# A change to a kernel

A Trainium2 kernel in raw Bass. Each change is traced through the code before it is run; then its result is given, and at the end why.

## The inputs

From the reference program:

~~~python
kernel_name = 'mk_perceiver_d4_seqx_r4_ac1f24'
~~~

The reference program's inputs, by name, type and shape:

~~~text
x: float32 [16, 64, 256]
ctx_768: float32 [16, 1024, 192]
mask_BxS2_bk0: bool [16, 1024]
L0_xattn_Wq: float32 [256, 256]
L0_xattn_Wk: float32 [256, 192]
L0_xattn_Wv: float32 [256, 192]
L0_xattn_Wo: float32 [256, 256]
L0_attn_ln_w: float32 [256]
L0_attn_ln_b: float32 [256]
L0_attn_in_proj_w: float32 [1288, 256]
L0_attn_conv_w: float32 [768, 4]
L0_attn_conv_b: float32 [768]
L0_attn_dt_bias: float32 [8]
L0_attn_A_log: float32 [8]
L0_attn_D: float32 [8]
L0_attn_norm_w: float32 [512]
L0_attn_out_proj_w: float32 [256, 512]
L0_ffn_gate_w: float32 [8, 256]
L0_ffn_up_w: float32 [8, 256, 256]
L0_ffn_up_b: float32 [8, 256]
L0_ffn_down_w: float32 [8, 256, 256]
L0_ffn_down_b: float32 [8, 256]
L0_ffn_sh_up_w: float32 [256, 256]
L0_ffn_sh_up_b: float32 [256]
L0_ffn_sh_down_w: float32 [256, 256]
L0_ffn_sh_down_b: float32 [256]
L1_xattn_Wq: float32 [256, 512]
L1_xattn_Wk: float32 [192, 512]
L1_xattn_Wv: float32 [192, 512]
L1_xattn_Wo: float32 [512, 256]
L1_xattn_bo: float32 [256]
L1_attn_norm_w: float32 [256]
L1_attn_in_proj_w: float32 [1024, 256]
L1_attn_in_proj_b: float32 [1024]
L1_attn_conv_w: float32 [512, 512, 4]
L1_attn_conv_b: float32 [512]
L1_attn_out_proj_w: float32 [256, 512]
L1_attn_out_proj_b: float32 [256]
L1_attn_A_log: float32 [512, 16]
L1_attn_D_param: float32 [512]
L1_attn_dt: float32 [512]
L1_attn_B_param: float32 [512, 16]
L1_attn_C_param: float32 [512, 16]
L1_ffn_gate_w: float32 [8, 256]
L1_ffn_w1: float32 [8, 256, 1024]
L1_ffn_b1: float32 [8, 1024]
L1_ffn_w2: float32 [8, 1024, 256]
L1_ffn_b2: float32 [8, 256]
L2_xattn_Wq: float32 [256, 512]
L2_xattn_Wk: float32 [192, 512]
L2_xattn_Wv: float32 [192, 512]
L2_xattn_Wo: float32 [512, 256]
L2_xattn_bo: float32 [256]
L2_attn_in_proj_w: float32 [1024, 256]
L2_attn_conv_w: float32 [512, 1, 4]
L2_attn_conv_b: float32 [512]
L2_attn_x_proj_w: float32 [48, 512]
L2_attn_dt_proj_w: float32 [512, 16]
L2_attn_dt_proj_b: float32 [512]
L2_attn_A_log: float32 [512, 16]
L2_attn_D: float32 [512]
L2_attn_norm_w: float32 [512]
L2_attn_out_proj_w: float32 [256, 512]
L2_ffn_gate_w: float32 [8, 256]
L2_ffn_correction_bias: float32 [8]
L2_ffn_Wg: float32 [8, 256, 128]
L2_ffn_Wu: float32 [8, 256, 128]
L2_ffn_Wd: float32 [8, 128, 256]
L2_ffn_Wg_s: float32 [256, 128]
L2_ffn_Wu_s: float32 [256, 128]
L2_ffn_Wd_s: float32 [128, 256]
L3_xattn_ln_x_g: float32 [192]
L3_xattn_ln_x_b: float32 [192]
L3_xattn_ln_l_g: float32 [256]
L3_xattn_ln_l_b: float32 [256]
L3_xattn_qn_g: float32 [64]
L3_xattn_kn_g: float32 [64]
L3_xattn_Wq: float32 [256, 256]
L3_xattn_Wkv: float32 [512, 192]
L3_xattn_Wlkv: float32 [512, 256]
L3_xattn_Wo: float32 [256, 256]
L3_xattn_bo: float32 [256]
L3_attn_Wq: float32 [256, 256]
L3_attn_Wk: float32 [256, 256]
L3_attn_Wv: float32 [256, 256]
L3_attn_Wo: float32 [256, 256]
L3_ffn_wg: float32 [256, 8]
L3_ffn_w1: float32 [8, 256, 1024]
L3_ffn_b1: float32 [8, 1024]
L3_ffn_w2: float32 [8, 1024, 256]
L3_ffn_b2: float32 [8, 256]
~~~

## The kernel

This version passes the check below. Parts that the changes do not touch are left out, as marked.

~~~python
from contextlib import ExitStack, contextmanager
import numpy as np
import concourse.bass as bass
from concourse import mybir
ALU = mybir.AluOpType
ACT = mybir.ActivationFunctionType
AX = mybir.AxisListType
F32 = mybir.dt.float32
F32R = mybir.dt.float32r
P = 128
B, T, D = 16, 64, 256
N = B * T
S, DC = 1024, 192
CD = D // P
HALF = 512
SEMS = 40
class Core:
    def __init__(self, nc, dram, ctx):
        self.nc, self.dram = nc, dram
        sb = lambda name, shape: ctx.enter_context(nc.sbuf_tensor(name, shape, F32))
# ... lines 21 to 24 left out
        self.ident = sb("ident", [P, P])
# ... lines 26 to 29 left out
    def stage(self, name, *signals):
        nc = self.nc
        self.count += 1
        tag = f"{name}{self.count}_"
        with ExitStack() as ctx:
            def sb(n, shape, dt=F32):
                return ctx.enter_context(nc.sbuf_tensor(tag + n, shape, dt))
            def ps(n, shape, dt=F32):
                return ctx.enter_context(nc.psum_tensor(tag + n, shape, dt))
            assert len(signals) <= SEMS
            yield (sb, ps, *self.sem_pool[:len(signals)])
        if signals:
            nums = [s.num for s in self.sem_pool[:len(signals)]]
            assert nums == list(range(nums[0], nums[0] + len(nums)))
            nc.all_engine_barrier(sems_to_clear=range(nums[0], nums[-1] + 1))
# ... lines 45 to 64 left out
def layernorm(k, src, dst, eps, affine=None, centre=True, width=CD):
    nc = k.nc
    with k.stage("ln", "mean_ready", "centred", "squared", "var_ready", "shifted", "rooted",
# ... lines 68 to 76 left out
        with nc.Block() as block:
# ... lines 78 to 103 left out
            def _(dve):
# ... lines 105 to 119 left out
                for q, (n, c) in enumerate(items):
                    at = bass.ts(n, HALF)
# ... lines 122 to 134 left out
def context_attention(k, name, heads, scale, bias):
# ... lines 136 to 138 left out
    NC = HALF // P
    HQ = heads * T
    NJ = HQ // P
    NK = S // P
    W = per * T
    KR = DC - P
    with ExitStack() as ctx:
        keep = lambda n, shape: ctx.enter_context(nc.sbuf_tensor(f"{name}_{n}", shape, F32))
        qT = keep("qT", [P, NC, N])
        oT = keep("oT", [P, NC, N])
        wkT = keep("wkT", [P, NC, 2 * P])
        wv = keep("wv", [P, 2, HALF])
        wo = keep("wo", [P, NC, D])
        bo = keep("bo", [P, CD])
        with nc.sbuf_tensor(name + "_wq", [P, CD, HALF], F32) as wq:
# ... lines 154 to 158 left out
        with k.stage("att", "ctx0_landed", "ctx1_landed", "q_zero", "q_blocked", "split_step", "split_ready",
# ... lines 160 to 164 left out
            landed = (ctx0_landed, ctx1_landed)
# ... lines 166 to 170 left out
            qblk = sb("qblk", [P, 2, NC, W])
# ... lines 172 to 190 left out
            with nc.Block() as block:
# ... lines 192 to 240 left out
                def _(pe):
                    def scores(b, s, j):
# ... lines 243 to 248 left out
                        for n in range(2):
                            to, at = sc[:, j % 2, bass.ts(n, HALF)], bass.ts(n, HALF)
# ... lines 251 to 328 left out
                def _(dve):
                    def row_max(b, j):
                        dve.wait_ge(scored, b * NJ + (j + 1))
                        dve.tensor_reduce(nmax[:, j:j + 1], sc[:, j % 2, :], AX.X, ALU.max,
                                          negate=True).then_inc(maxed, 1)
# ... lines 334 to 363 left out
        add_projection(k, oT, wo, NC, bias=bo if bias else None)
E = 8
NT = N // P
# ... lines 367 to 382 left out
def gate(k, name, combT, top, softmax, eps, factor=1.0, grouped=False, capacity=None):
    nc = k.nc
    comb_dram = k.comb
    with k.stage("gate", "landed", "logits_ready", "scores_in", "scores_out", "counted", "valued", "comb_ready",
# ... lines 387 to 393 left out
        bias = sb("bias", [P, E])
# ... lines 395 to 401 left out
        mask = sb("mask", [P, 2, NT, E])
# ... lines 403 to 516 left out
def experts(k, name, hidden, func, gated, up_bias, down_bias, shared, gate_args):
# ... lines 518 to 524 left out
    with nc.sbuf_tensor(f"{name}_combT", [E, N], F32) as combT:
        gate(k, name, combT, **gate_args)
        with k.stage("moe", "landed0", "landed1", "shared_landed", "up_done", "activated", "scaled",
# ... lines 528 to 530 left out
            landed = (landed0, landed1)
# ... lines 532 to 546 left out
            with nc.Block() as block:
# ... lines 548 to 609 left out
                def _(act):
                    act.sem_inc(scaled, R)
                    def run(items, first, arrive):
                        for q, (s, j) in enumerate(items):
# ... lines 614 to 616 left out
                            act.activation(h[:, q % R, :], up_ps[:, q % R, 0, :], func,
                                           bias=bu[:, s, j // 2:j // 2 + 1] if up_bias else 0.0
# ... lines 619 to 689 left out
def add_projection(k, src, weights, chunks_in, more=None, bias=None):
# ... lines 691 to 748 left out
def state_space_duality(k):
    nc = k.nc
    H, DI = 8, 512
    IC = DI // P
    layernorm_src = k.xT
    with ExitStack() as ctx:
# ... lines 755 to 764 left out
        bar = keep("bar", [P, P])
# ... lines 766 to 778 left out
        with nc.sbuf_tensor("ssd_raw", [P, 6, N], F32) as raw:
# ... lines 780 to 801 left out
        with k.stage("ssd", "tile_in", "grams", "cums", "cols_ready", "x_turned", "cols_taken", "diffed", "masked",
# ... lines 803 to 814 left out
            with nc.Block() as block:
# ... lines 816 to 827 left out
                def _(pe):
                    def before(t, s):
# ... lines 830 to 832 left out
                        pe.transpose(g_ps[:, s, P + H:P + 2 * H], din[:, s, 0, :],
                                     k.ident[0:H, 0:H]).then_inc(cols_ready, 1)
# ... lines 835 to 855 left out
                def _(act):
                    with act.Fori(0, NT // 2) as i:
                        for s in range(2):
                            act.wait_ge(masked, i * 2 + (s + 1))
                            act.activation(dec[:, s], dec[:, s], ACT.Exp).then_inc(decayed, 1)
                @block.vector
                def _(dve):
                    dve.sem_inc(diffed, 1)
                    def before(t, s):
# ... lines 865 to 875 left out
                        dve.tensor_tensor(dec[:, s], dec[:, s], over(bar[:], 1, H), ALU.add).then_inc(masked, 1)
# ... lines 877 to 892 left out
        add_projection(k, y, wout, IC, more=k.xn)
def long_convolution(k):
    nc = k.nc
    DI, NS = 512, 16
    IC = DI // P
    PAD = 3
    with ExitStack() as ctx:
# ... lines 900 to 920 left out
        with k.stage("kern", "act_in", "act_out", "step") as (sb, ps, act_in, act_out, step):
# ... lines 922 to 926 left out
            with nc.Block() as block:
                @block.scalar
                def _(act):
# ... lines 930 to 935 left out
                    for c in range(IC):
                        act.activation(e[:, c], e[:, c], ACT.Exp).then_inc(act_out, 1)
# ... lines 938 to 962 left out
        with nc.sbuf_tensor("lc_pad", [P, IC, B * (T + PAD)], F32) as pad:
            padded = pad[:].rearrange("p c (b t) -> p c b t", t=T + PAD)
            with nc.sbuf_tensor("lc_u", [P, CD, N], F32) as u:
# ... lines 966 to 976 left out
            with k.stage("fullconv", "ready", "taken") as (sb, ps, ready, taken):
                bank = ps("bank", [P, 4, HALF])
                items = [(m, n) for m in range(IC) for n in range(2)]
                with nc.Block() as block:
                    @block.tensor
                    def _(pe):
                        for q, (m, n) in enumerate(items):
# ... lines 984 to 990 left out
                            mm.then_inc(ready, 1)
                    @block.scalar
                    def _(act):
                        for q, (m, n) in enumerate(items):
                            act.wait_ge(ready, q + 1)
                            act.activation(xs[:, m, bass.ts(n, HALF)], bank[:, q % 4, :], ACT.Silu,
                                           bias=cvb[:, m:m + 1]).then_inc(taken, 1)
        with nc.sbuf_tensor("lc_y", [P, IC, N], F32) as y:
# ... lines 999 to 1013 left out
def softplus(k, v, parts, rows=P):
    nc = k.nc
    with k.stage("softplus", "absed", "exped", "shifted", "logged", "topped", "lost") as (
# ... lines 1017 to 1019 left out
        with nc.Block() as block:
            @block.scalar
            def _(act):
                for c in range(parts):
                    act.wait_ge(absed, c + 1)
                    act.activation(e[:, c, :], e[:, c, :], ACT.Exp, scale=-1.0).then_inc(exped, 1)
# ... lines 1026 to 1029 left out
            def _(dve):
# ... lines 1031 to 1039 left out
                for c in range(parts):
                    dve.wait_ge(exped, c + 1)
# ... lines 1042 to 1054 left out
def selective_scan(k):
    nc = k.nc
    DI, NS = 512, 16
    IC = DI // P
    HB = B // 2
    nm, d = "L2_attn_", k.dram
    with ExitStack() as ctx:
# ... lines 1062 to 1069 left out
        with ExitStack() as early:
# ... lines 1071 to 1090 left out
            with k.stage("bc", "stored") as (sb, ps, stored):
                with nc.Block() as block:
                    @block.sync
                    def _(sp):
                        sp.dma_start(k.bc, xd[NS:3 * NS, 0, :]).then_inc(stored, 16)
                        sp.wait_ge(stored, 16)
            project(k, xd[0:NS], wdt, 1, IC,
                    lambda act, m, n, bank: act.activation(delta[:, m, bass.ts(n, HALF)], bank, ACT.Identity,
                                                           bias=dtb[:, m:m + 1]))
        softplus(k, delta, IC)
        y = keep("y", [P, IC, N])
        with k.stage("scan", "rows_landed", "a_ready", "in_taken", "decay_out", "decay_ready", "drive_ready",
# ... lines 1103 to 1118 left out
            with nc.Block() as block:
# ... lines 1120 to 1129 left out
                def _(act):
                    act.activation(av[:], alog[:], ACT.Exp).then_inc(a_exped, 1)
# ... lines 1132 to 1158 left out
                def _(dve):
                    dve.sem_inc(scanned, RING)
                    dve.sem_inc(summed, RING)
                    dve.sem_inc(read_out, RING)
# ... lines 1163 to 1165 left out
                    for g in range(2):
                        dve.wait_ge(rows_landed, (g + 1) * 2 * NS * 16)
                        with dve.Fori(0, IC) as c:
# ... lines 1169 to 1173 left out
                            dve.tensor_copy(ac[:], av[:, bass.ds(c * NS, NS)]).then_inc(in_taken, 1)
# ... lines 1175 to 1215 left out
def correlation_attention(k):
    nc = k.nc
    heads, dk, slot = 16, 16, 32
    per, IC = P // slot, HALF // P
    nm, d = "L3_attn_", k.dram
    with ExitStack() as ctx:
        keep = lambda n, shape: ctx.enter_context(nc.sbuf_tensor(f"corr_{n}", shape, F32))
        wqk = keep("wqk", [P, CD, 2 * HALF])
        wv = keep("wv", [P, CD, HALF])
# ... lines 1225 to 1227 left out
        oT = keep("oT", [P, IC, N])
# ... lines 1229 to 1241 left out
        with k.stage("qk", "ready", "squared", "var_ready", "copied", "added") as (
# ... lines 1243 to 1247 left out
            with nc.Block() as block:
                @block.tensor
                def _(pe):
                    for q in range(len(items) + 1):
                        if q < len(items):
# ... lines 1253 to 1258 left out
                            mm.then_inc(ready, 1)
# ... lines 1260 to 1266 left out
                def _(act):
                    for q, (m, n) in enumerate(items):
                        act.wait_ge(ready, q + 1)
# ... lines 1270 to 1280 left out
        with k.stage("corr", "zeroed", "batch_in", "v_ready", "v_taken", "scored", "shifted", "exped", "normed",
# ... lines 1282 to 1284 left out
            W = per * T
            xb = sb("xb", [P, 2, CD, 2, T])
            qblk = sb("qblk", [P, 2, IC, W])
            vb = sb("vb", [P, 2, HALF])
            sm = sb("sm", [P, 2, 2 * IC, T])
            row = sb("row", [P, 2, 3, 2 * IC])
            pT = sb("pT", [P, IC, P])
            s_ps = ps("s_ps", [P, 2, 2 * IC, T])
# ... lines 1293 to 1295 left out
            with nc.Block() as block:
                @block.gpsimd
                def _(pool):
                    pool.memset(qblk[:], 0.0).then_inc(zeroed, 1)
                    pool.wait_ge(zeroed, 1)
                    def take(b, s):
                        if not (isinstance(b, int) and b == 0):
                            pool.wait_ge(batch_in, b * (per + 1))
                        pool.tensor_copy(xb[:, s], over(k.xn[:, :, bass.ds(b * T, T)], 2, 2)).then_inc(batch_in, 1)
                        pool.wait_ge(batch_in, b * (per + 1) + 1)
                        for g in range(per):
                            r = slice(g * slot, (g + 1) * slot)
                            pool.tensor_copy(qblk[r, s, :, bass.ts(g, T)],
                                             qk[r, 0:IC, bass.ds(b * T, T)]).then_inc(batch_in, 1)
                    take(0, 0)
                    take(1, 1)
                    with pool.Fori(1, B // 2) as i:
                        for s in range(2):
                            pool.wait_ge(scored, i * 2 + (s - 1))
                            take(i * 2 + s, s)
                @block.tensor
                def _(pe):
                    def before(b, s):
                        pe.wait_ge(batch_in, (b + 1) * (per + 1))
# ... lines 1320 to 1326 left out
                        mm.then_inc(scored, 1)
                    def after(b, s):
                        pe.wait_ge(normed, b + 1)
# ... lines 1330 to 1332 left out
                        mm.then_inc(turned, 1)
# ... lines 1334 to 1340 left out
                        mm.then_inc(mixed, 1)
# ... lines 1342 to 1347 left out
                def _(act):
                    act.sem_inc(v_taken, 1)
                    act.sem_inc(out_taken, 1)
                    with act.Fori(0, B // 2) as i:
# ... lines 1352 to 1355 left out
                        for s in range(2):
                            b = i * 2 + s
                            act.wait_ge(shifted, b + 1)
                            act.activation(sm[:, s], sm[:, s], ACT.Exp, scale=1.0 / dk).then_inc(exped, 1)
                        for s in range(2):
                            b = i * 2 + s
                            act.wait_ge(mixed, b + 1)
# ... lines 1363 to 1367 left out
                def _(dve):
                    def norm(b, s, base):
                        dve.wait_ge(exped, b + 1)
                        dve.tensor_reduce(row[:, s, 1, :], sm[:, s], AX.X, ALU.add).then_inc(step, 1)
# ... lines 1372 to 1374 left out
                        dve.tensor_tensor(sm[:, s], sm[:, s], over(row[:, s, 2, :], 2, T),
                                          ALU.mult).then_inc(normed, 1)
                    with dve.Fori(0, B // 2) as i:
                        for s in range(2):
                            dve.wait_ge(scored, i * 2 + (s + 1))
                            dve.tensor_reduce(row[:, s, 0, :], s_ps[:, s], AX.X, ALU.max).then_inc(step, 1)
                            dve.wait_ge(step, i * 6 + (s + 1))
                            dve.tensor_tensor(sm[:, s], s_ps[:, s], over(row[:, s, 0, :], 2, T),
# ... lines 1383 to 1385 left out
                        for s in range(2):
                            dve.wait_ge(turned, i * 2 + (s + 1))
                            dve.tensor_copy(pT[:], t_ps[:]).then_inc(turned_v, 1)
        add_projection(k, oT, wo, IC)
def masked_cross_attention(k):
    nc = k.nc
    heads, dk = 4, 64
    IC = heads * dk // P
    NK = S // P
    KEYS = S + T
    KR = DC - P
    nm, d = "L3_xattn_", k.dram
    with ExitStack() as ctx:
        keep = lambda n, shape: ctx.enter_context(nc.sbuf_tensor(f"mx_{n}", shape, F32))
        wq = keep("wq", [P, CD, IC * P])
        wl = keep("wl", [P, CD, 2 * IC * P])
        wc = keep("wc", [P, 3, 2 * IC * P])
# ... lines 1403 to 1408 stand in the diff
        lnx = keep("lnx", [P, 2, 3])
        qg = keep("qg", [P, 2])
        pair = keep("pair", [P, P])
        lat = keep("lat", [P, CD, N])
        qT = keep("qT", [P, IC, N])
        oT = keep("oT", [P, IC, N])
# ... lines 1415 to 1436 stand in the diff
                sb, ps, spread, bias_ready, scaled, sums_ready, centred, split, step):
            bB = sb("bB", [P, 2, P])
            b_ps = ps("b_ps", [P, 2 * IC * P])
            s_ps = ps("s_ps", [P, 2 * IC * P])
            with nc.Block() as block:
                @block.tensor
                def _(pe):
# ... lines 1444 to 1448 left out
                    for c in range(2):
                        mm = pe.matmul(s_ps[:], k.ones[:], wc[:, c, :], start=c == 0, stop=c == 1)
                    mm.then_inc(sums_ready, 1)
                @block.vector
                def _(dve):
# ... lines 1454 to 1461 left out
                    dve.tensor_copy(bkb[:], b_ps[:, 0:IC * P])
                    dve.wait_ge(sums_ready, 1)
# ... lines 1464 to 1468 left out
                    for c in range(2):
                        dve.tensor_copy(wv[:, c, :], wc[:, c, IC * P:2 * IC * P]).then_inc(split, 1)
                    for c in range(2):
                        dve.tensor_copy(wkH[:, c, :], wc[:, 2 * c, 0:IC * P]).then_inc(split, 1)
# ... lines 1473 to 1476 left out
                    dve.tensor_copy(wv[KR:KR + 1, 1, :], b_ps[KR:KR + 1, IC * P:2 * IC * P])
# ... lines 1478 to 1480 left out
        project(k, lat, wq, CD, IC, lambda act, m, n, bank: act.copy(qT[:, m, bass.ts(n, HALF)], bank))
        with k.stage("qnorm", "squared", "summed", "shifted", "rooted", "step") as (
# ... lines 1483 to 1485 left out
            with nc.Block() as block:
                @block.scalar
                def _(act):
                    act.activation(sq[:], qT[:], ACT.Square).then_inc(squared, 1)
# ... lines 1490 to 1499 left out
                @block.vector
                def _(dve):
                    link = Chain(dve, step)
                    dve.wait_ge(rooted, 1)
# ... lines 1504 to 1512 stand in the diff
    KW = IC * P
    NK = S // P
    KEYS = S + T
    KR = DC - P
    G = NK // 2
    KUSES = G + 1
# ... lines 1519 to 1534 stand in the diff
        cL = sb("cL", [P, 2, S], F32R)
# ... lines 1536 to 1542 stand in the diff
        mv = sb("mv", [P, NK, 2])
        rs = sb("rs", [P, 2, NK])
        kv = sb("kv", [P, NK + 1, KW])
        sq = sb("sq", [P, NK + 1, KW])
        rn = sb("rn", [P, NK + 1, heads])
        keysT = sb("keysT", [P, 2, IC, KEYS])
        vl = sb("vl", [P, 2, KW])
        sm = sb("sm", [P, IC, (NK + 1) * P])
        pT = sb("pT", [P, IC, NK + 1, P])
        col = sb("col", [P, 3, IC])
# ... lines 1553 to 1556 left out
        s_ps = ps("s_ps", [P, 3, HALF])
# ... lines 1558 to 1560 left out
        def every_batch(eng, step_of):
            with eng.Fori(0, B // 2 - 1) as i:
                step_of(i, 0, 2)
                step_of(i, 1, 2)
            step_of(B // 2 - 1, 0, 1)
            step_of(B // 2 - 1, 1, 0)
# ... lines 1567 to 1570 left out
        with nc.Block() as block:
            @block.sync
            def _(sp):
                def load_t(b):
                    sp.dma_start(cT[:, 0, :], d["ctxT"][b, 0:P, :]).then_inc(t_landed, 16)
                    for g in range(2):
# ... lines 1577 to 1588 stand in the diff
                load_n(1)
                with sp.Fori(1, B // 2) as i:
                    for s in range(2):
                        b = i * 2 + s
                        sp.wait_ge(split_ready, b)
# ... lines 1594 to 1601 stand in the diff
                pool.memset(kv[:], 1.0).then_inc(set_up, 1)
                pool.memset(pT[:], 0.0).then_inc(set_up, 1)
                pool.memset(vl[:], 0.0).then_inc(set_up, 1)
                pool.memset(mixT[:], 0.0).then_inc(set_up, 1)
                pool.memset(xs[:], 1.0).then_inc(set_up, 1)
                pool.memset(sm[:], 0.0).then_inc(set_up, 1)
# ... lines 1608 to 1619 stand in the diff
                                       ).then_inc(xs_ready, 1)
                    pool.wait_ge(xs_ready, b + 1)
                def split(b, s):
                    pool.wait_ge(t_landed, b * 48 + 48)
                    x = cT[:, 0, :].rearrange("p (j q) -> p j q", q=P)
                    pool.tensor_tensor(cH[:, s].rearrange("p (j q) -> p j q", q=P), x, over(k.ones[:], 1, NK),
                                       ALU.mult).then_inc(split_step, 1)
                    pool.tensor_copy(cR[:, s], cT[:, 1, :]).then_inc(split_step, 1)
                    pool.wait_ge(split_step, b * 3 + 2)
                    pool.tensor_tensor(cL[:, s], cT[:, 0, :], cH[:, s].bitcast(F32), ALU.subtract
                                       ).then_inc(split_step, 1)
                    pool.wait_ge(split_step, b * 3 + 3)
                    pool.tensor_tensor(cR[KR:P, s], cT[KR:P, 1, :], cR[KR:P, s].bitcast(F32), ALU.subtract
                                       ).then_inc(split_ready, 1)
                    pool.wait_ge(split_ready, b + 1)
                def batch(i, s, more):
                    b = i * 2 + s
                    if more >= 1:
# ... lines 1638 to 1640 left out
                    if more >= 2:
# ... lines 1642 to 1649 left out
            def _(pe):
                def free(i, s, v):
                    pe.wait_ge(taken[bank_of(s, v)], nth(i, s, v) + 1)
                def copied(i, s, v):
                    pe.wait_ge(taken[bank_of(s, v)], nth(i, s, v) + 2)
                def project_keys(i, s, g):
                    q = (i * 2 + s) * KUSES + g
# ... lines 1657 to 1663 stand in the diff
                            at, bank = bass.ts(2 * g + t, P), to[:, bass.ts(t, KW)]
                            pe.matmul(bank, cH[:, s, at], wkH[:, 0, :], start=True, stop=False)
                            pe.matmul(bank, cH[:, s, at], wkL[:, 0, :], start=False, stop=False)
                            pe.matmul(bank, cL[:, s, at], wkH[:, 0, :], start=False, stop=False)
                            pe.matmul(bank, cR[:, s, at], wkH[:, 1, :], start=False, stop=False)
                            mm = pe.matmul(bank, cR[:, s, at], wkL[:, 1, :], start=False, stop=True)
                    else:
                        for c in range(CD):
                            mm = pe.matmul(to[0:T, :], lb[:, s, c, :], wl[:, c, :], start=c == 0, stop=c == CD - 1)
                    mm.then_inc(kproj, 1)
                def turn_keys(i, s, v):
                    if v == 0:
                        pe.wait_ge(keys_ready, i * 2 + (s + 1))
                    free(i, s, v)
                    to = tp[:, bank_of(s, v), :]
                    for c in range(IC):
                        for t in range(2 if v < G else 1):
                            mm = pe.transpose(to[:, c * 2 * P + t * P:c * 2 * P + (t + 1) * P],
                                              kv[:, 2 * v + t, bass.ts(c, P)], k.ident[:])
                    mm.then_inc(turned, 1)
                def scores(i, s, c):
                    b = i * 2 + s
# ... lines 1686 to 1695 stand in the diff
                    for g in range(PUSES):
                        v = KUSES + PUSES * c + g
                        free(i, s, v)
                        for t in range(4 if g < 2 else 1):
                            j = 4 * g + t
                            mm = pe.transpose(tp[:, bank_of(s, v), bass.ts(t, P)], sm[:, c, bass.ts(j, P)], k.ident[:])
                        mm.then_inc(turned, 1)
                def mix_rows(i, s, c):
# ... lines 1704 to 1710 left out
                    mm.then_inc(mixed, 1)
                def turn_mix(i, s, c):
                    pe.wait_ge(normed, (i * 2 + s) * IC + (c + 1))
                    pe.transpose(av[:, 2 * P:3 * P], mix[:, 0:P], k.ident[:])
                    pe.transpose(av[0:KR + 1, 3 * P:4 * P], mix[:, P:DC + 1], k.ident[:]).then_inc(mix_turned, 1)
                def project_mix(i, s, c):
                    pe.wait_ge(mix_taken, (i * 2 + s) * IC + (c + 1))
                    pe.matmul(av[:, 0:P], wv[:, 0, bass.ts(c, P)], mixT[:, 0, :], start=True, stop=False)
                    pe.matmul(av[:, 0:P], wv[:, 1, bass.ts(c, P)], mixT[:, 1, :], start=False, stop=False)
                    pe.matmul(av[:, 0:P], vl[:, s, bass.ts(c, P)], pT[:, c, NK, :], start=False, stop=True
                              ).then_inc(projected, 1)
                def batch(i, s, more):
                    ahead = after(i, s)
# ... lines 1724 to 1748 left out
                pe.wait_ge(set_up, 7)
# ... lines 1750 to 1754 left out
            def copy_keys(eng, copy, mine, i, s, v):
                if bank_of(s, v) != mine:
                    return
                eng.wait_ge(turned, i * (2 * USES) + (USES * s + v + 1))
                w = 2 * P if v < G else T
                copy(keysT[:, s, :, v * 2 * P:v * 2 * P + w],
                     tp[:, mine, :].rearrange("p (c q) -> p c q", c=IC)[:, :, 0:w]).then_inc(taken[mine], 1)
            def copy_probs(eng, copy, mine, i, s, c):
                for g in range(PUSES):
# ... lines 1764 to 1766 left out
                    eng.wait_ge(turned, i * (2 * USES) + (USES * s + v + 1))
# ... lines 1768 to 1772 left out
            @block.scalar
            def _(act):
                act.sem_inc(taken0, 1)
                act.sem_inc(out_taken, 1)
# ... lines 1777 to 1783 stand in the diff
                    act.wait_ge(kp_taken, b * KUSES + 2 + (2, KUSES)[part])
                    j = (slice(0, 4), slice(4, NK + 1))[part]
                    act.activation(sq[:, j, :], kv[:, j, :], ACT.Square).then_inc(squared, 1)
                def root_var(i, s):
                    act.wait_ge(var_ready, i * 2 + (s + 1))
                    act.activation(mv[:, :, 1], mv[:, :, 1], ACT.Sqrt).then_inc(var_rooted, 1)
                def root_sums(i, s):
                    act.wait_ge(sums_ready, (i * 2 + s) * 2 + 2)
                    act.activation(rn[:], rn[:], ACT.Sqrt, scale=1.0 / dk).then_inc(sums_rooted, 1)
# ... lines 1793 to 1796 left out
                def take_out(i, s, c):
                    b = i * 2 + s
                    act.wait_ge(projected, b * IC + (c + 1))
                    for g in range(2):
                        r = slice(g * dk, (g + 1) * dk)
                        cp = act.copy(oT[r, c, bass.ds(b * T, T)], av[r, bass.ts(g, T)])
                    cp.then_inc(out_taken, 1)
                def batch(i, s, more):
                    ahead = after(i, s)
                    exp(i, s, 0)
                    if more:
                        square(*ahead, 0)
                    exp(i, s, 1)
# ... lines 1810 to 1822 stand in the diff
                    take_mix(i, s, 1)
                    if more:
# ... lines 1825 to 1830 stand in the diff
                square(0, 0, 0)
                square(0, 0, 1)
                root_sums(0, 0)
                root_var(0, 1)
                for v in range(KUSES):
                    copy_keys(act, act.copy, 0, 0, 0, v)
                every_batch(act, batch)
            @block.vector
# ... lines 1839 to 1845 stand in the diff
                    dve.wait_ge(n_landed, b * 16 + 16)
                    for j in range(NK):
                        link.mark(dve.bn_stats(st[:, j, :], land[:, j, :]))
                    link.wait()
# ... lines 1850 to 1855 left out
                def invert_std(i, s):
                    dve.wait_ge(var_rooted, i * 2 + (s + 1))
                    dve.reciprocal(rs[:, s, :], mv[:, :, 1]).then_inc(rs_ready, 1)
                def take_keys(i, s, g):
# ... lines 1860 to 1863 left out
                    at = kp[:, (s * KUSES + g) % 2, :]
                    if g < G:
                        for t in range(2):
                            j = 2 * g + t
                            cp = dve.scalar_tensor_tensor(kv[:, j, :], at[:, bass.ts(t, KW)], rs[:, s, j:j + 1],
                                                          bkb[:], ALU.mult, ALU.add)
                    else:
                        dve.tensor_copy(kv[0:T, NK, :], at[0:T, 0:KW])
                        cp = dve.tensor_copy(vl[0:T, s, :], at[0:T, KW:2 * KW])
                    cp.then_inc(kp_taken, 1)
                def sums(i, s, part):
                    dve.wait_ge(squared, (i * 2 + s) * 2 + (part + 1))
                    j = (slice(0, 4), slice(4, NK + 1))[part]
                    dve.tensor_reduce(rn[:, j, :], sq[:, j, :].rearrange("p j (h q) -> p j h q", q=dk), AX.X, ALU.add
                                      ).then_inc(sums_ready, 1)
                def norm_keys(i, s, link):
                    dve.wait_ge(sums_rooted, i * 2 + (s + 1))
                    link(dve.tensor_scalar(rn[:], rn[:], 1e-8, None, ALU.max))
# ... lines 1882 to 1898 stand in the diff
                    dve.reciprocal(col[:, 2, c:c + 1], col[:, 1, c:c + 1]).then_inc(inverted, 1)
                    dve.wait_ge(inverted, b * (2 * IC) + (2 * c + 1))
                    dve.tensor_scalar(sm[:, c, S:KEYS], sm[:, c, S:KEYS], col[:, 2, c:c + 1], None, ALU.mult
                                      ).then_inc(inverted, 1)
                def norm_mix(i, s, c):
                    dve.wait_ge(mixed, (i * 2 + s) * IC + (c + 1))
                    dve.tensor_scalar(mix[:], av[:, 0:DC + 1], col[:, 2, c:c + 1], None, ALU.mult
                                      ).then_inc(normed, 1)
                CHAINED = NK + 4 + 2
# ... lines 1908 to 1919 stand in the diff
                        take_keys(*ahead, 3)
                        take_keys(*ahead, 4)
                    scale_latents(i, s, 1)
# ... lines 1923 to 1934 stand in the diff
                    if more:
                        for v in range(KUSES):
                            copy_keys(dve, dve.tensor_copy, 1, *ahead, v)
                link = Chain(dve, step)
                stats(0, 0, link)
                invert_std(0, 0)
                for g in range(KUSES):
                    take_keys(0, 0, g)
                for part in range(2):
                    sums(0, 0, part)
                stats(0, 1, link)
                norm_keys(0, 0, link)
                invert_std(0, 1)
# ... lines 1948 to 1963 left out
def layouts(x):
    a = {}
    a["xT"] = chunks(x["x"].reshape(N, D).T)
    a["ident"] = np.eye(P, dtype=np.float32)
# ... lines 1968 to 2065 left out
ORDER = ["L0_xattn", "L0_attn", "L0_ffn", "L1_xattn", "L1_attn", "L1_ffn", "L2_xattn", "L2_attn", "L2_ffn",
         "L3_xattn", "L3_attn", "L3_ffn"]
def build(nc, dram, steps=None):
    with ExitStack() as ctx:
        k = Core(nc, dram, ctx)
# ... lines 2071 to 2077 stand in the diff
        store_result(k)
def kernel(**inputs):
    import concourse.bacc as bacc
    from concourse.bass_utils import run_bass_kernel_spmd
    nc = bacc.Bacc("TRN2", target_bir_lowering=False, num_devices=1)
    arrays = {"in_" + n: np.ascontiguousarray(v) for n, v in layouts({n: np.asarray(v) for n, v in inputs.items()}).items()}
    dram = {n[3:]: nc.dram_tensor(n, v.shape, mybir.dt.from_np(v.dtype), kind="ExternalInput").ap()
            for n, v in arrays.items()}
    dram["outT"] = nc.dram_tensor("outT", (P, CD, N), F32, kind="ExternalOutput").ap()
# ... lines 2087 to 2089 left out
    return np.ascontiguousarray(out.transpose(1, 0, 2).reshape(D, N).T.reshape(B, T, D))
~~~

## The check

Each version is built for the chip and then run in the instruction-level simulator with its race detector on. The run must end, and the outputs must be finite and agree with the reference within bounds. A version can fail by a data race, a semaphore race, a deadlock, NaN or inf, wrong values, a read of memory that it has not written, or a refusal by the build. The simulator fills memory that was never written with NaN and refuses most reads of bytes that still belong to an earlier tile.

## Change 1, to the kernel above

~~~diff
--- before.py
+++ after.py
@@ -1403,6 +1403,7 @@
         wkH, wkL = (ctx.enter_context(nc.sbuf_tensor(f"mx_wk{n}", [P, 2, IC * P], F32R)) for n in "HL")
         wv = keep("wv", [P, 2, IC * P])
         bkb = keep("bkb", [P, IC * P])
+        bars = ctx.enter_context(nc.sbuf_tensor("mx_bars", [P, S], F32R))
         wo = keep("wo", [P, IC, D])
         bo = keep("bo", [P, CD])
         lnl = keep("lnl", [P, 2, CD])
@@ -1415,22 +1416,21 @@
         prefetch(k, (lnl[:], d[nm + "lnl"]), (lnx[:], d[nm + "lnx"]), (qg[:], d[nm + "qg"]), (pair[:], d["pair"]),
                  (wq[:], d[nm + "Wq"]), (wc[:], d[nm + "Wkv"]), (wl[:], d[nm + "Wlkv"]), (wo[:], d[nm + "Wo"]),
                  (bo[:], d[nm + "bo"]))
-        with k.stage("mask", "landed", "cast", "ready", "stored") as (sb, ps, landed, cast, ready, stored):
+        with k.stage("mask", "landed", "cleared", "cast") as (sb, ps, landed, cleared, cast):
             m8 = sb("m8", [B, S // 4], mybir.dt.uint32)
             mf = sb("mf", [B, S])
             with nc.Block() as block:
                 @block.sync
                 def _(sp):
                     sp.dma_start(m8[:], d["mask"]).then_inc(landed, 16)
-                    sp.wait_ge(ready, 1)
-                    sp.dma_start(k.bar_rows, mf[:]).then_inc(stored, 16)
-                    sp.wait_ge(stored, 16)
                 @block.vector
                 def _(dve):
+                    dve.memset(bars[:].bitcast(F32), 0.0).then_inc(cleared, 1)
                     dve.wait_ge(landed, 16)
                     dve.tensor_copy(mf[:], m8[:].bitcast(mybir.dt.uint8)).then_inc(cast, 1)
+                    dve.wait_ge(cleared, 1)
                     dve.wait_ge(cast, 1)
-                    dve.tensor_scalar(mf[:], mf[:], -1.0, 1e30, ALU.add, ALU.mult).then_inc(ready, 1)
+                    dve.tensor_scalar(bars[0:B, :], mf[:], -1.0, 1e30, ALU.add, ALU.mult)
         layernorm(k, k.xT, k.xn, 1e-5)
         layernorm(k, k.xn, lat, 1e-5, affine=(lnl[:, 0, :], lnl[:, 1, :]))
         with k.stage("fold", "spread", "bias_ready", "scaled", "sums_ready", "centred", "split", "step") as (
@@ -1504,9 +1504,9 @@
                     link(dve.tensor_scalar(sq[:], sq[:], 1e-8, None, ALU.max))
                     link(dve.reciprocal(sq[:], sq[:]))
                     dve.scalar_tensor_tensor(qT[:], qT[:], qg[:, 0:1], sq[:], ALU.mult, ALU.mult)
-        attend_masked(k, wl, wkH, wkL, wv, bkb, lat, qT, oT)
+        attend_masked(k, wl, wkH, wkL, wv, bkb, bars, lat, qT, oT)
         add_projection(k, oT, wo, IC, bias=bo)
-def attend_masked(k, wl, wkH, wkL, wv, bkb, lat, qT, oT):
+def attend_masked(k, wl, wkH, wkL, wv, bkb, bars, lat, qT, oT):
     nc = k.nc
     heads, dk = 4, 64
     IC = heads * dk // P
@@ -1519,16 +1519,15 @@
     PUSES = 3
     USES = KUSES + IC * PUSES
     d = k.dram
-    with k.stage("mx", "t_landed", "n_landed", "bar0_landed", "bar1_landed", "set_up", "batch_in", "split_step",
+    with k.stage("mx", "t_landed", "n_landed", "set_up", "batch_in", "split_step",
                  "split_ready", "xs_ready", "var_ready", "var_rooted", "rs_ready", "kproj", "kp_taken", "squared",
-                 "sums_ready", "sums_rooted", "keys_ready", "turned", "taken0", "taken1", "scored", "s_taken",
+                 "sums_ready", "sums_rooted", "keys_ready", "turned", "taken0", "taken1", "scored",
                  "maxed", "exped", "inverted", "mixed", "normed", "mix_turned", "mix_taken", "projected",
                  "out_taken", "step") as (
-            sb, ps, t_landed, n_landed, bar0_landed, bar1_landed, set_up, batch_in, split_step, split_ready,
+            sb, ps, t_landed, n_landed, set_up, batch_in, split_step, split_ready,
             xs_ready, var_ready, var_rooted, rs_ready, kproj, kp_taken, squared, sums_ready, sums_rooted,
-            keys_ready, turned, taken0, taken1, scored, s_taken, maxed, exped, inverted, mixed, normed,
+            keys_ready, turned, taken0, taken1, scored, maxed, exped, inverted, mixed, normed,
             mix_turned, mix_taken, projected, out_taken, step):
-        bar_landed = (bar0_landed, bar1_landed)
         taken = (taken0, taken1)
         cT = sb("cT", [P, 2, S])
         cH = sb("cH", [P, 2, S], F32R)
@@ -1536,7 +1535,7 @@
         cR = sb("cR", [P, 2, S], F32R)
         land = sb("land", [P, NK, DC])
         xs = sb("xs", [P, 2, NK, DC + 1])
-        bar = sb("bar", [P, 2, S])
+        pick = sb("pick", [P, 2, P], F32R)
         lb = sb("lb", [P, 2, CD, T])
         qblk = sb("qblk", [P, 2, IC, P])
         st = sb("st", [P, NK, 6])
@@ -1577,12 +1576,8 @@
                         sp.dma_start(cT[g * KR:(g + 1) * KR, 1, :], d["ctxT"][b, P:DC, :]).then_inc(t_landed, 16)
                 def load_n(b):
                     sp.dma_start(land[:], d["ctx"][b].rearrange("(j p) d -> p j d", p=P)).then_inc(n_landed, 16)
-                def load_bar(b, s):
-                    sp.dma_start(bar[:, s], k.bar_rows[b].partition_broadcast(P)).then_inc(bar_landed[s], 16)
                 load_t(0)
                 load_n(0)
-                load_bar(0, 0)
-                load_bar(1, 1)
                 sp.wait_ge(split_ready, 1)
                 load_t(1)
                 sp.wait_ge(xs_ready, 1)
@@ -1594,8 +1589,6 @@
                         load_t(b)
                         sp.wait_ge(xs_ready, b)
                         load_n(b)
-                        sp.wait_ge(s_taken, (b - 1) * IC + 1)
-                        load_bar(b, s)
             @block.gpsimd
             def _(pool):
                 pool.memset(qblk[:], 0.0).then_inc(set_up, 1)
@@ -1608,12 +1601,13 @@
                 pool.wait_ge(set_up, 7)
                 def take(b, s):
                     pool.tensor_copy(lb[:, s], lat[:, :, bass.ds(b * T, T)]).then_inc(batch_in, 1)
-                    pool.wait_ge(batch_in, b * 3 + 1)
+                    pool.tensor_copy(pick[:, s, :], k.ident[:, bass.ds(b, 1)].broadcast_to([P, P])).then_inc(batch_in, 1)
+                    pool.wait_ge(batch_in, b * 4 + 2)
                     for g in range(2):
                         r = slice(g * dk, (g + 1) * dk)
                         pool.tensor_copy(qblk[r, s, :, bass.ts(g, T)],
                                          qT[r, :, bass.ds(b * T, T)]).then_inc(batch_in, 1)
-                    pool.wait_ge(batch_in, b * 3 + 3)
+                    pool.wait_ge(batch_in, b * 4 + 4)
                 def scale(b, s):
                     pool.wait_ge(rs_ready, b + 1)
                     pool.tensor_tensor(xs[:, s, :, 0:DC], land[:], over(rs[:, s, :], 2, DC), ALU.mult
@@ -1657,7 +1651,7 @@
                     pe.wait_ge(kp_taken, q + 1)
                     if g == 0:
                         pe.wait_ge(split_ready, i * 2 + (s + 1))
-                        pe.wait_ge(batch_in, (i * 2 + s) * 3 + 3)
+                        pe.wait_ge(batch_in, (i * 2 + s) * 4 + 4)
                     to = kp[:, (s * KUSES + g) % 2, :]
                     if g < G:
                         for t in range(2):
@@ -1686,10 +1680,13 @@
                     if c == 0:
                         copied(i, s, KUSES - 2)
                         copied(i, s, KUSES - 1)
-                    pe.wait_ge(s_taken, b * IC + (c + 1))
-                    for n, (at, w) in enumerate(((0, HALF), (HALF, HALF), (S, T))):
-                        mm = pe.matmul(s_ps[:, n, 0:w], qblk[:, s, c, :], keysT[:, s, c, at:at + w],
-                                       start=True, stop=True)
+                    if c:
+                        pe.wait_ge(exped, b * IC + c)
+                    for n in range(2):
+                        pe.matmul(s_ps[:, n, :], qblk[:, s, c, :], keysT[:, s, c, bass.ts(n, HALF)],
+                                  start=True, stop=False)
+                        pe.matmul(s_ps[:, n, :], pick[:, s, :], bars[:, bass.ts(n, HALF)], start=False, stop=True)
+                    mm = pe.matmul(s_ps[:, 2, 0:T], qblk[:, s, c, :], keysT[:, s, c, S:KEYS], start=True, stop=True)
                     mm.then_inc(scored, 1)
                 def turn_probs(i, s, c):
                     pe.wait_ge(exped, (i * 2 + s) * IC + (c + 1))
@@ -1777,7 +1774,7 @@
                 act.wait_ge(set_up, 7)
                 def exp(i, s, c):
                     act.wait_ge(maxed, (i * 2 + s) * IC + (c + 1))
-                    act.activation(sm[:, c, 0:KEYS], sm[:, c, 0:KEYS], ACT.Exp, bias=col[:, 0, c:c + 1],
+                    act.activation(sm[:, c, 0:KEYS], s_ps[:].rearrange("p a q -> p (a q)")[:, 0:KEYS], ACT.Exp, bias=col[:, 0, c:c + 1],
                                    accum_out=col[:, 1, c:c + 1]).then_inc(exped, 1)
                 def square(i, s, part):
                     b = i * 2 + s
@@ -1810,13 +1807,11 @@
                     if more:
                         square(*ahead, 1)
                     copy_probs(act, act.copy, 0, i, s, 0)
+                    if more:
+                        root_sums(*ahead)
                     copy_probs(act, act.copy, 0, i, s, 1)
                     take_mix(i, s, 0)
                     take_out(i, s, 0)
-                    if more:
-                        root_sums(*ahead)
-                    if more == 2:
-                        root_var(i + 1, s)
                     if more:
                         copy_keys(act, act.copy, 0, *ahead, 0)
                         copy_keys(act, act.copy, 0, *ahead, 1)
@@ -1825,6 +1820,8 @@
                         copy_keys(act, act.copy, 0, *ahead, 2)
                         copy_keys(act, act.copy, 0, *ahead, 3)
                     take_out(i, s, 1)
+                    if more == 2:
+                        root_var(i + 1, s)
                     if more:
                         copy_keys(act, act.copy, 0, *ahead, 4)
                 root_var(0, 0)
@@ -1839,7 +1836,6 @@
             def _(dve):
                 dve.sem_inc(taken1, 1)
                 dve.sem_inc(kp_taken, 2)
-                dve.sem_inc(s_taken, 1)
                 dve.wait_ge(set_up, 7)
                 def stats(i, s, link):
                     b = i * 2 + s
@@ -1882,17 +1878,11 @@
                     link(dve.reciprocal(rn[:], rn[:]))
                     keys = kv[:].rearrange("p j (h q) -> p j h q", q=dk)
                     dve.tensor_tensor(keys, keys, over(rn[:], 3, dk), ALU.mult).then_inc(keys_ready, 1)
-                def mask_and_max(i, s, c):
+                def row_max(i, s, c):
                     b = i * 2 + s
-                    if c == 0:
-                        dve.wait_ge(bar_landed[s], i * 16 + 16)
                     dve.wait_ge(scored, b * IC + (c + 1))
-                    dve.tensor_copy(sm[:, c, S:KEYS], s_ps[:, 2, 0:T])
-                    dve.tensor_tensor(sm[:, c, 0:S], s_ps[:, 0:2, :].rearrange("p a q -> p (a q)"), bar[:, s],
-                                      ALU.add).then_inc(s_taken, 1)
-                    dve.wait_ge(s_taken, b * IC + (c + 2))
-                    dve.tensor_reduce(col[:, 0, c:c + 1], sm[:, c, 0:KEYS], AX.X, ALU.max, negate=True
-                                      ).then_inc(maxed, 1)
+                    dve.tensor_reduce(col[:, 0, c:c + 1], s_ps[:].rearrange("p a q -> p (a q)")[:, 0:KEYS], AX.X,
+                                      ALU.max, negate=True).then_inc(maxed, 1)
                 def scale_latents(i, s, c):
                     b = i * 2 + s
                     dve.wait_ge(exped, b * IC + (c + 1))
@@ -1908,12 +1898,12 @@
                 def batch(i, s, more):
                     ahead = after(i, s)
                     link = Chain(dve, step, (i * 2 + s) * CHAINED + (2 * (NK + 4) + 2))
-                    mask_and_max(i, s, 0)
+                    row_max(i, s, 0)
                     if more:
                         take_keys(*ahead, 0)
                         take_keys(*ahead, 1)
                     scale_latents(i, s, 0)
-                    mask_and_max(i, s, 1)
+                    row_max(i, s, 1)
                     if more:
                         sums(*ahead, 0)
                         take_keys(*ahead, 2)
@@ -1923,12 +1913,11 @@
                     copy_probs(dve, dve.tensor_copy, 1, i, s, 0)
                     if more:
                         sums(*ahead, 1)
+                        norm_keys(*ahead, link)
                     copy_probs(dve, dve.tensor_copy, 1, i, s, 1)
                     norm_mix(i, s, 0)
                     if more == 2:
                         stats(i + 1, s, link)
-                    if more:
-                        norm_keys(*ahead, link)
                     norm_mix(i, s, 1)
                     if more == 2:
                         invert_std(i + 1, s)
@@ -2071,7 +2060,6 @@
         k.comb = nc.dram_tensor("comb_rows", (E, N), F32).ap()
         load_constants(k)
         k.bc = nc.dram_tensor("state_rows", (32, N), F32).ap()
-        k.bar_rows = nc.dram_tensor("bar_rows", (B, S), F32).ap()
         for name in ORDER:
             if steps is None or name in steps:
                 dict(STEPS)[name](k)
~~~

### Trace

1. Hunks in order.
- `bars` [P, S] F32R is added in the outer scope, 4 KiB per partition.
- The mask stage drops the DRAM store. It memsets `bars` and writes rows 0:B; its semaphores become `landed, cleared, cast`.
- `bars` is passed to `attend_masked`. The semaphores `bar0_landed`, `bar1_landed`, `s_taken` go.
- `bar` [P,2,S] (8 KiB) is replaced by `pick` [P,2,P] F32R (1 KiB).
- sync: `load_bar` and its `s_taken` wait go.
- Pool `take`: the `pick` copy is added, and `batch_in` goes from 3 to 4 per batch; PE's wait follows.
- PE `scores`: the mask is added by a second matmul into `s_ps` banks 0 and 1; the `s_taken` wait becomes `exped` when c is 1.
- ACT: `exp` reads `s_ps`; `root_sums` moves before `copy_probs` 1; `root_var` moves after `take_out(i, s, 1)`.
- DVE: `mask_and_max` becomes `row_max`; `norm_keys` moves before `copy_probs` 1.
- `k.bar_rows` is removed.

2. Mask stage. Is the second write of `bars` ordered after the memset? `dve.wait_ge(cleared, 1)` stands between them, and `cast` orders `mf`. The tensor_scalar carries no increment, but the stage ends in `nc.all_engine_barrier`, and two further stages run before PE reads `bars`. Rows 16 to 127 are zero from the memset, so no NaN meets a zero weight. Whether the builder objects to F32R bytes filled through `.bitcast(F32)` is not something the Trainium skill says.

3. Arithmetic of the mask. `pick[k, s, m] = ident[k, b]`, so `pick.T @ bars` gives `bars[b, n]` on every row: 0 or about -1e30. Rounding of -1e30 does not matter, because its exponential is 0. The first matmul has `start=True`, the second `start=False`, in the same bank and columns. The PSUM page of the Trainium skill states that a matmul without first_mm adds where the bit is set, so the sum is formed. Each output is 512 fp32, one bank.

4. `batch_in`. Batch 0: the lat copy and `pick` give 2, wait 2; two `qblk` copies give 4, wait 4. Batch 1 ends at 8, batch 15 at 64. PE waits `(i * 2 + s) * 4 + 4`, which matches. Could `pick[:, s]` be overwritten while batch b-2 still reads it? Pool's outer wait is left out, but `qblk[:, s]` has the same last reader, `scores(b-2, 1)`, and `take` has no wait on PE between the two writes. The wait that protects `qblk` must therefore come earlier and covers `pick`.

5. `s_ps` reuse. For c = 1, PE waits `exped >= 2b+1`, after `exp(b, 0)` has read the banks; `row_max(b, 0)` came before that through `maxed`. For c = 0 no direct wait is printed. `scores(b, 0)` waits for the copies of v = 3 and 4. ACT's key copies come after `exp(b-1, 1)` and `copy_probs` 1 in its FIFO, and the latter needs `turn_probs(b-1, 1)`, which waits `exped`. With one of those two copies on ACT, DVE, ACT and PE take turns on the banks. The 1088 columns read are banks 0, 1 and 64 columns of bank 2, all written.

6. `sm` is now written by ACT. Its previous readers are PE's `turn_probs(b-1, c)` and DVE's `scale_latents(b-1, c)`. ACT waits `maxed`, which follows `scored(b, c)` on PE and stands later in DVE's order. Closed by `act.wait_ge(maxed, ...)`.

7. The moved `root_sums` and `norm_keys`. ACT waits for `sums(ahead, 1)`, which DVE issues after its `copy_probs` 0. That needs `square(ahead, 1)`, which ACT issues before its own `copy_probs` 0. DVE's `norm_keys` then waits `sums_rooted`. No edge runs back through `copy_probs` 1, so there is no cycle. The chain takes 14 steps per full batch in either order, and the starting value 26 is two `stats` of 12 plus 2.

8. The moved `root_var`. New ACT tail: `copy_keys` 0 and 1, `take_mix(i, s, 1)`, `copy_keys` 2 and 3, `take_out(i, s, 1)`, `root_var(i + 1, s)`, `copy_keys` 4. DVE tail: `norm_mix(i, s, 1)`, `invert_std(i + 1, s)`, then every `copy_keys(dve, dve.tensor_copy, 1, *ahead, v)`. `invert_std` begins `dve.wait_ge(var_rooted, i * 2 + (s + 1))`, met only by `root_var`. So all of DVE's key copies for the next batch now wait until ACT is past its copies 0 to 3. Can ACT get past them without DVE?

9. Which engine copies which v? The body of `bank_of` is left out. What is printed: it takes `s`; there are two `taken` banks; `USES = 5 + 2*3 = 11`; the running use number is `USES * s + v`. Two banks alternating over running uses give parity of `11s + v`. For s = 0, ACT (bank 0) has v = 0, 2, 4. For s = 1, ACT has v = 1, 3 and DVE has v = 0, 2, 4.

10. First batch, i = 0, s = 0, `more` = 2, ahead = (0, 1).
- PE's `turn_keys` v = 0 uses bank 1 and v = 1 uses bank 0; both were freed by `copy_probs`. ACT copies v = 1.
- `turn_keys` v = 2 uses bank 1 again. `free` waits `taken1 >= nth + 1`, that is, DVE's copy of v = 0.
- ACT reaches `copy_keys(..., 3)`, which waits `turned >= 0 + (11 + 3 + 1) = 15`. Only 11 + 2 = 13 increments exist until v = 2 is turned.
- DVE finishes `norm_mix` 1 and stops in `invert_std(1, 0)` on `var_rooted >= 3`. The prologue supplied 2: `root_var(0, 0)` and `root_var(0, 1)`.
- The third increment comes from ACT's `root_var(1, 0)`, which stands after the `copy_keys` 3 on which ACT is stopped.

11. The cycle: ACT waits for `turned` 15, PE waits for `taken1`, DVE waits for `var_rooted` 3, and ACT holds `root_var`. Could an earlier DVE copy break it? DVE's only key copies for ahead are in the loop after `invert_std`. Could `var_rooted` be met otherwise? Only `root_var` increments it. In the old code `root_var` stood before ACT's `copy_keys` 0, and `stats(i + 1, s)` came before `norm_mix` 1, so the chain was open.

12. The other parity. For ahead with s = 0, ACT's v = 0 and 2 do not need DVE, but PE's v = 3 needs DVE's v = 1 copy. If PE issues v = 3 before `project_mix(i, s, 1)`, `take_out` 1 would block in the same way. PE's order is left out, so this stays open; step 10 does not need it.

13. Space: within `attend_masked`, +4 +1 -8 KiB per partition, a decrease. The removed `s_taken` and `bar_landed` have no remaining use in the printed lines.

14. Weighing. The mask matmul, `pick`, `s_ps` and `sm` accesses close. Building F32R `bars` through a bitcast memset leaves a small doubt about a refusal. The moved `root_var` closes a wait cycle over ACT, PE and DVE in the first batch, on every schedule, resting on the bank alternation deduced in step 9. The forecast is a hang.

Verdict before the run: it deadlocks (chance of passing: 9 in 100).

### Result

The version deadlocked.

~~~text
DeadlockException: Deadlock detected!
simulate(): machine quiescent with 15 timeline(s) still parked — deadlock:
  Core 0: DVE waits for PE, PE waits for DVE.
  The program has branches, so an instruction said to be still to come may never run.
  Core 0: DVE is stuck at I-12924 (Reciprocal, kernel.py:1854): pool8 (Sem108) is 2 and must be >= 3. PE I-13789 (Matmult, kernel.py:1331) would add 1, but comes 481 instructions after I-12007, where PE is stuck; 4 more instructions would add to it.
  Core 0: PE is stuck at I-12007 (Matmult, kernel.py:1675): pool18 (Sem118) is 6 and must be >= 7. DVE I-12861 (TensorCopy, kernel.py:1766) adds 1 on each pass of its loop, and DVE is stuck in that loop at I-12924; 19 more instructions would add to it.
  Core 0: SP is stuck at I-11573 (DMACopy, kernel.py:1578): pool6 (Sem106)
~~~

## Trying a fix

Steps 8 to 11 found it. `pool8` at 2, needing 3, is `var_rooted` in `invert_std(1, 0)`; `pool18` at 6, needing 7, is `taken1` before key use v = 2. The printed PE line 1331 belongs to another stage. `root_var` must precede ACT's next-batch key copies.

~~~diff
--- before.py
+++ after.py
@@ -1813,4 +1813,6 @@
                     take_mix(i, s, 0)
                     take_out(i, s, 0)
+                    if more == 2:
+                        root_var(i + 1, s)
                     if more:
                         copy_keys(act, act.copy, 0, *ahead, 0)
@@ -1821,6 +1823,4 @@
                         copy_keys(act, act.copy, 0, *ahead, 3)
                     take_out(i, s, 1)
-                    if more == 2:
-                        root_var(i + 1, s)
                     if more:
                         copy_keys(act, act.copy, 0, *ahead, 4)
~~~

ACT now issues `root_var` before its first key copy. It needs `stats(i + 1, s)`, which DVE issues after `norm_mix` 0 and before `invert_std`, so DVE can pass to its key copies and raise `taken1`. No count or space changes, and the earlier `root_sums` and `norm_keys` stay. The remaining risk is a race or a value fault in the new `s_ps` and mask path that the deadlock hid; the trace closes those accesses. Chance of passing: 88 in 100.

The patched version passed the check.

The run confirms that the wait cycle is gone and that no race or wrong value showed behind it; the patched version was not run on a chip. The message does not print where ACT stops. Its "DVE waits for PE" comes from line 1331, a later stage's use of the same pool semaphore; in this stage only ACT's `root_var` raises `var_rooted`. That `stats` raises `var_ready` stands in left-out lines. The patch cures the fault. It gives up the late place of `root_var`, so ACT's key copies stand behind the wait for `var_ready` again. "`root_var` must precede" is too strong: moving DVE's copy loop ahead of `invert_std` also opens this cycle. The batch orders of PE and Pool, on which that order also depends, are left out.

## Why change 1 failed

The rule comes from the code: a wait blocks everything behind it on its engine. Before the change, `root_var` stood ahead of ACT's key copies and needed only `stats`, which DVE issued before `norm_mix` 1, so `invert_std` could always be released. The hang page of the Trainium skill lists unsatisfiable semaphore waits as a cause of hangs, so a chip would hang too (not run).

The trace in hindsight. The forecast was right, and steps 8 to 11 decided it. Step 2 undercounts with "two further stages run": two `layernorm` calls, "fold", `project` and "qnorm" stand between. Step 9's bank parity rested on the left-out `bank_of`; the reported `taken1` values agree with it. Step 10 guessed that ACT gets as far as key copy 3; PE's left-out order could stop ACT earlier, at `take_mix(i, s, 1)`, still before `root_var`. The builder did accept `bars` filled through a bitcast. Step 12's second cycle was not reached in the failing run; the patched version no longer has it, since `root_var` precedes `take_out(i, s, 1)`.

To carry over. When a producer is moved later on one engine, list the waits it now stands behind, and check that none needs work that its consumer's engine issues only after waiting for that producer.
